# Merging the Silu and Softplus table sections of the ACT step schedule and moving the later steps of the software pipeline earlier

A Trainium2 kernel in raw Bass, reviewed for correctness before it was run.

## The reference

~~~python
import numpy as np
import jax
import jax.numpy as jnp
def _softmax(x, axis=-1):
    return jax.nn.softmax(x, axis=axis)
def _gelu(x):
    return jax.nn.gelu(x, approximate=True)
def _silu(x):
    return jax.nn.silu(x)
def _sigmoid(x):
    return jax.nn.sigmoid(x)
def _layernorm(x, axis=-1, eps=1e-05):
    m = jnp.mean(x, axis=axis, keepdims=True)
    v = jnp.var(x, axis=axis, keepdims=True)
    return (x - m) / jnp.sqrt(v + eps)
def _scatter_add(tgt, idx, src, axis=0):
    return tgt.at[idx].add(src)
def _segment_sum(src, seg, n):
    return jax.ops.segment_sum(src, seg, n)
kernel_name = 'mk_adaln_d1_jaxref_r8_e0be88'
def setup_inputs(seed: int=0):
    np.random.seed(seed)
    _w = jnp.asarray
    def _L0_attn_setup():
        import jax, jax.numpy as jnp
        import numpy as np
        D_MODEL = 128
        D_INNER = 2 * D_MODEL
        D_STATE = 16
        D_CONV = 4
        DT_RANK = D_MODEL // 16
        B, L = (2, 128)
        def _causal_depthwise_conv(u, conv_w, conv_b):
            K = conv_w.shape[-1]
            u = jnp.pad(u, ((0, 0), (0, 0), (K - 1, 0)))
            y = jax.lax.conv_general_dilated(u, conv_w, window_strides=(1,), padding='VALID', dimension_numbers=('NCH', 'OIH', 'NCH'), feature_group_count=u.shape[1])
            return y + conv_b[None, :, None]
        def _selective_scan(u, delta, A, Bm, Cm, D_skip):
            dA = jnp.exp(jnp.einsum('ble,en->blen', delta, A))
            dBu = jnp.einsum('ble,bln,ble->blen', delta, Bm, u)
            def step(h, inp):
                dA_t, dBu_t, C_t = inp
                h = dA_t * h + dBu_t
                y_t = jnp.einsum('ben,bn->be', h, C_t)
                return (h, y_t)
            h0 = jnp.zeros((u.shape[0], A.shape[0], A.shape[1]), dtype=u.dtype)
            xs = (jnp.swapaxes(dA, 0, 1), jnp.swapaxes(dBu, 0, 1), jnp.swapaxes(Cm, 0, 1))
            _, ys = jax.lax.scan(step, h0, xs)
            y = jnp.swapaxes(ys, 0, 1)
            return y + u * D_skip[None, None, :]
        key = jax.random.key(seed)
        ks = jax.random.split(key, 12)
        s = lambda fan_in: 1.0 / np.sqrt(fan_in)
        x = jax.random.normal(ks[0], (B, L, D_MODEL), dtype=jnp.float32)
        W_in = jax.random.normal(ks[1], (D_MODEL, 2 * D_INNER), dtype=jnp.float32) * s(D_MODEL)
        conv_w = jax.random.normal(ks[2], (D_INNER, 1, D_CONV), dtype=jnp.float32) * s(D_CONV)
        conv_b = jax.random.normal(ks[3], (D_INNER,), dtype=jnp.float32) * 0.02
        W_xp = jax.random.normal(ks[4], (D_INNER, DT_RANK + 2 * D_STATE), dtype=jnp.float32) * s(D_INNER)
        W_dt = jax.random.normal(ks[5], (DT_RANK, D_INNER), dtype=jnp.float32) * s(DT_RANK)
        dt = jnp.exp(jax.random.uniform(ks[6], (D_INNER,)) * (np.log(0.1) - np.log(0.001)) + np.log(0.001))
        dt_bias = dt + jnp.log(-jnp.expm1(-dt))
        A_log = jnp.log(jnp.broadcast_to(jnp.arange(1, D_STATE + 1, dtype=jnp.float32), (D_INNER, D_STATE)))
        D_skip = jnp.ones((D_INNER,), dtype=jnp.float32)
        W_out = jax.random.normal(ks[7], (D_INNER, D_MODEL), dtype=jnp.float32) * s(D_INNER)
        return {'x': x, 'W_in': W_in, 'conv_w': conv_w, 'conv_b': conv_b, 'W_xp': W_xp, 'W_dt': W_dt, 'dt_bias': dt_bias, 'A_log': A_log, 'D_skip': D_skip, 'W_out': W_out}
    _L0_attn_in = _L0_attn_setup()
    def _L0_ffn_setup():
        import jax, jax.numpy as jnp
        import numpy as np
        D_MODEL = 128
        DEPTH = 8
        M = 2 ** DEPTH
        N_INTERNAL = M - 1
        B, T = (8, 512)
        def _leaf_probs(gate):
            BT = gate.shape[0]
            lp = jnp.ones((BT, M), dtype=gate.dtype)
            for level in range(DEPTH):
                n = 2 ** level
                half = M // (2 * n)
                g = gate[:, n - 1:2 * n - 1]
                f = jnp.stack([1.0 - g, g], axis=-1)
                f = jnp.broadcast_to(f[..., None], (BT, n, 2, half))
                lp = lp * f.reshape(BT, M)
            return lp
        key = jax.random.key(seed)
        ks = jax.random.split(key, 7)
        x = jax.random.normal(ks[0], (B, T, D_MODEL), dtype=jnp.float32)
        Wq = jax.random.normal(ks[1], (D_MODEL, D_MODEL), dtype=jnp.float32) * 0.02
        routers = jax.random.normal(ks[2], (N_INTERNAL, D_MODEL), dtype=jnp.float32) * 0.02
        leaf_keys = jax.random.normal(ks[3], (M, D_MODEL), dtype=jnp.float32) * 0.02
        leaf_values = jax.random.normal(ks[4], (M, D_MODEL), dtype=jnp.float32) * 0.02
        Wout_w = jax.random.normal(ks[5], (D_MODEL, D_MODEL), dtype=jnp.float32) * 0.02
        Wout_b = jax.random.normal(ks[6], (D_MODEL,), dtype=jnp.float32) * 0.02
        return {'x': x, 'Wq': Wq, 'routers': routers, 'leaf_keys': leaf_keys, 'leaf_values': leaf_values, 'Wout_w': Wout_w, 'Wout_b': Wout_b}
    _L0_ffn_in = _L0_ffn_setup()
    _L0_c = _w((lambda *s: np.random.randn(*s).astype(np.float32) * 0.05)(2, 128))
    _L0_wmod = _w((lambda *s: np.random.randn(*s).astype(np.float32) * 0.05)(128, 6 * 128) * 128 ** (-0.5))
    _d = {'L0_attn_x': _L0_attn_in['x'], 'L0_attn_W_in': _L0_attn_in['W_in'], 'L0_attn_conv_w': _L0_attn_in['conv_w'], 'L0_attn_conv_b': _L0_attn_in['conv_b'], 'L0_attn_W_xp': _L0_attn_in['W_xp'], 'L0_attn_W_dt': _L0_attn_in['W_dt'], 'L0_attn_dt_bias': _L0_attn_in['dt_bias'], 'L0_attn_A_log': _L0_attn_in['A_log'], 'L0_attn_D_skip': _L0_attn_in['D_skip'], 'L0_attn_W_out': _L0_attn_in['W_out'], 'L0_ffn_Wq': _L0_ffn_in['Wq'], 'L0_ffn_routers': _L0_ffn_in['routers'], 'L0_ffn_leaf_keys': _L0_ffn_in['leaf_keys'], 'L0_ffn_leaf_values': _L0_ffn_in['leaf_values'], 'L0_ffn_Wout_w': _L0_ffn_in['Wout_w'], 'L0_ffn_Wout_b': _L0_ffn_in['Wout_b'], 'L0_c': _L0_c, 'L0_wmod': _L0_wmod}
    _x0 = _d['L0_attn_x']
    _d['L0_attn_x'] = jax.random.normal(jax.random.fold_in(jax.random.key(seed), 1), (2, 2048, 128), dtype=_x0.dtype)
    del _x0
    return _d
def reference(L0_attn_x, L0_attn_W_in, L0_attn_conv_w, L0_attn_conv_b, L0_attn_W_xp, L0_attn_W_dt, L0_attn_dt_bias, L0_attn_A_log, L0_attn_D_skip, L0_attn_W_out, L0_ffn_Wq, L0_ffn_routers, L0_ffn_leaf_keys, L0_ffn_leaf_values, L0_ffn_Wout_w, L0_ffn_Wout_b, L0_c, L0_wmod):
    def _L0_attn_ref(x, W_in, conv_w, conv_b, W_xp, W_dt, dt_bias, A_log, D_skip, W_out):
        import jax, jax.numpy as jnp
        import numpy as np
        D_MODEL = 128
        D_INNER = 2 * D_MODEL
        D_STATE = 16
        D_CONV = 4
        DT_RANK = D_MODEL // 16
        B, L = (2, 128)
        def _causal_depthwise_conv(u, conv_w, conv_b):
            K = conv_w.shape[-1]
            u = jnp.pad(u, ((0, 0), (0, 0), (K - 1, 0)))
            y = jax.lax.conv_general_dilated(u, conv_w, window_strides=(1,), padding='VALID', dimension_numbers=('NCH', 'OIH', 'NCH'), feature_group_count=u.shape[1])
            return y + conv_b[None, :, None]
        def _selective_scan(u, delta, A, Bm, Cm, D_skip):
            dA = jnp.exp(jnp.einsum('ble,en->blen', delta, A))
            dBu = jnp.einsum('ble,bln,ble->blen', delta, Bm, u)
            def step(h, inp):
                dA_t, dBu_t, C_t = inp
                h = dA_t * h + dBu_t
                y_t = jnp.einsum('ben,bn->be', h, C_t)
                return (h, y_t)
            h0 = jnp.zeros((u.shape[0], A.shape[0], A.shape[1]), dtype=u.dtype)
            xs = (jnp.swapaxes(dA, 0, 1), jnp.swapaxes(dBu, 0, 1), jnp.swapaxes(Cm, 0, 1))
            _, ys = jax.lax.scan(step, h0, xs)
            y = jnp.swapaxes(ys, 0, 1)
            return y + u * D_skip[None, None, :]
        xz = x @ W_in
        xp, z = jnp.split(xz, 2, axis=-1)
        u = _causal_depthwise_conv(jnp.swapaxes(xp, 1, 2), conv_w, conv_b)
        u = jax.nn.silu(jnp.swapaxes(u, 1, 2))
        x_dbl = u @ W_xp
        dt_r, Bm, Cm = jnp.split(x_dbl, [DT_RANK, DT_RANK + D_STATE], axis=-1)
        delta = jax.nn.softplus(dt_r @ W_dt + dt_bias)
        A = -jnp.exp(A_log)
        y = _selective_scan(u, delta, A, Bm, Cm, D_skip)
        y = y * jax.nn.silu(z)
        return y @ W_out
    def _L0_ffn_ref(x, Wq, routers, leaf_keys, leaf_values, Wout_w, Wout_b):
        import jax, jax.numpy as jnp
        import numpy as np
        D_MODEL = 128
        DEPTH = 8
        M = 2 ** DEPTH
        N_INTERNAL = M - 1
        B, T = (8, 512)
        def _leaf_probs(gate):
            BT = gate.shape[0]
            lp = jnp.ones((BT, M), dtype=gate.dtype)
            for level in range(DEPTH):
                n = 2 ** level
                half = M // (2 * n)
                g = gate[:, n - 1:2 * n - 1]
                f = jnp.stack([1.0 - g, g], axis=-1)
                f = jnp.broadcast_to(f[..., None], (BT, n, 2, half))
                lp = lp * f.reshape(BT, M)
            return lp
        Bv, Tv, d = x.shape
        q = jnp.einsum('btd,ed->bte', x, Wq)
        q_flat = q.reshape(Bv * Tv, d)
        gate = jax.nn.sigmoid(q_flat @ routers.T)
        leaf_prob = _leaf_probs(gate)
        ret = (leaf_prob @ leaf_values).reshape(Bv, Tv, d)
        return jnp.einsum('btd,ed->bte', ret, Wout_w) + Wout_b
    x = L0_attn_x
    mod = (_silu(L0_c) @ L0_wmod).reshape(L0_c.shape[0], 6, 1, -1)
    sa, ca, ga, sb, cb, gb = (mod[:, 0], mod[:, 1], mod[:, 2], mod[:, 3], mod[:, 4], mod[:, 5])
    ga = (2 * (ga >= 0) - 1) * jnp.maximum(jnp.abs(ga), 0.25)
    gb = (2 * (gb >= 0) - 1) * jnp.maximum(jnp.abs(gb), 0.25)
    h = _layernorm(x, axis=-1) * (1 + ca) + sa
    x = x + ga * _L0_attn_ref(h, L0_attn_W_in, L0_attn_conv_w, L0_attn_conv_b, L0_attn_W_xp, L0_attn_W_dt, L0_attn_dt_bias, L0_attn_A_log, L0_attn_D_skip, L0_attn_W_out)
    h = _layernorm(x, axis=-1) * (1 + cb) + sb
    x = x + gb * _L0_ffn_ref(h, L0_ffn_Wq, L0_ffn_routers, L0_ffn_leaf_keys, L0_ffn_leaf_values, L0_ffn_Wout_w, L0_ffn_Wout_b)
    return x
_drawn_inputs = setup_inputs
def setup_inputs(seed=0):
    import zlib
    import numpy as np
    out = dict(_drawn_inputs(seed))
    spreads = {'L0_attn_D_skip': (1.0, 0.6)}
    factors = {'L0_attn_conv_b': 8.0,
     'L0_attn_W_xp': 3.651,
     'L0_attn_W_dt': 7.571,
     'L0_attn_dt_bias': 6.864,
     'L0_attn_A_log': 7.46,
     'L0_ffn_Wq': 64.0,
     'L0_ffn_routers': 64.0,
     'L0_ffn_leaf_values': 64.0,
     'L0_ffn_Wout_w': 64.0,
     'L0_ffn_Wout_b': 64.0}
    for name, (base, spread) in spreads.items():
        noise = np.random.default_rng([zlib.crc32(name.encode()), seed]).standard_normal(out[name].shape)
        drawn = base * np.exp(spread * noise) if base else spread * noise
        out[name] = jnp.asarray(drawn.astype(out[name].dtype))
    for name, factor in factors.items():
        out[name] = (out[name] * factor).astype(out[name].dtype)
    return out
~~~

## The kernel before

This version passed the check below.

Parts that the change does not touch are left out, as marked.

~~~python
import math
import concourse.bass as bass
from concourse import mybir
from contextlib import ExitStack
def kernel_body(
    nc: bass.Bass,
    x: bass.AP,
    W_in: bass.AP,
    conv_w: bass.AP,
    conv_b: bass.AP,
    W_xp: bass.AP,
    W_dt: bass.AP,
    dt_bias: bass.AP,
    A_log: bass.AP,
    D_skip: bass.AP,
    W_out: bass.AP,
    Wq: bass.AP,
    routers: bass.AP,
    leaf_values: bass.AP,
    Wo: bass.AP,
    Wo_b: bass.AP,
    c: bass.AP,
    wmod: bass.AP,
    out: bass.AP,
):
    f32 = mybir.dt.float32
    bf16 = mybir.dt.bfloat16
    ALU = mybir.AluOpType
    ACT = mybir.ActivationFunctionType
    P = 128
    BATCH, L, DM = x.shape
    DI = W_out.shape[0]
    HALVES = DI // P
    R = W_dt.shape[0]
    N = (W_xp.shape[1] - R) // 2
    TAPS = conv_w.shape[2]
    HALO = TAPS - 1
    T = 512
    TILES = T // P
    CHUNKS = L // T
    GROUPS = BATCH * CHUNKS
    STEPS = N * HALVES
    K = GROUPS * STEPS
    NODES = routers.shape[0]
    LEAVES = leaf_values.shape[0]
    DEPTH = LEAVES.bit_length() - 1
    EPS = 1e-5
    GATE_MIN = 0.25
    QUARTERS = 4
    NQ = N // QUARTERS
    B_HI, C_ROW, B_MID, B_LO = 0, N, 64, 96
    PAIRS = K // HALVES
    RB, RY, RD, RH, RC, RW = 1, HALVES, 3, 4, 4, 4
    RM = {"f": 1, "t": 1}
    POOL_N = (2, 4, 7, 9, 12, 14)
    NB = len(POOL_N)
    AHEAD_POOL = 3
    AHEAD_EXP, AHEAD_FILL, AHEAD_DBU, LAG_SUM = 2, 3, 2, 5
    N_STATS, N_RSTD, N_OFF, N_XHAT = 19, 2, 3, 6
    F_SILU, F_SP, F_DU = 10, 17, (25, 26)
    F_HI, F_R1, F_MID, F_R2, F_LO = 21, 22, 23, 24, 25
    T_GATE, T_ADD, T_STATS, T_RSTD, T_OFF, T_XHAT = (4, 5), 12, 12, 19, 20, 24
    U_FIN = 24
    JOBS = {
        "f": {("xp", 0): (1, (0, 1)), ("xp", 1): (1, (3, 4)), ("z", 0): (1, (7,)), ("z", 1): (1, (8,)),
              ("dt", 0): (1, (11, 12)), ("xd", 0): (1, (18, 19)), ("tr", 0): (2, (28,))},
        "t": {("yt", 0): (-1, (6,)), ("yt", 1): (-1, (8,)), ("out", 0): (-1, (10,)), ("dt", 1): (1, (13, 14)),
              ("lp", 0): (-2, (19,)), ("lp", 1): (-2, (21,)), ("ff", 0): (-2, (23, 24)), ("tr", 0): (-1, (27,)),
              ("node", 0): (-1, (29,)), ("node", 1): (-1, (30,))},
    }
    BY_DVE = {"out", "ff"}
    FIRST_BY_HAND = {("f", "xp"): 1, ("f", "dt"): 1, ("t", "dt"): 1, ("f", "xd"): 1, ("f", "tr"): 2}
    Z_OF_0 = (29, 30)
    TR_OF_1 = STEPS - 1
    W_TURN, W_COPY, W_MUL, W_TAKE, W_SCALE = (3, 7), (5, 9), 10, 12, 20
    WARM_START = 9
    WARM_XHAT = 3
    FIRST, LAST = -1, GROUPS - 1
    BY_HAND = 2
    job_at, read_at, reads = {}, {"f": [], "t": []}, {}
    for side in JOBS:
        for g in range(FIRST, LAST + 1):
            for (name, part), (off, steps) in sorted(JOBS[side].items(), key=lambda job: job[1][1]):
                if FIRST_BY_HAND.get((side, name), 0) <= g + off < GROUPS:
                    job_at[side, name, part, g + off] = len(read_at[side])
                    by = "dve" if name in BY_DVE else "act"
                    reads[side, by] = reads.get((side, by), 0) + 1
                    read_at[side].append((side, by, reads[side, by]))
    ctx = ExitStack()
    with ctx:
        def sb(name, shape, dt=f32):
            return ctx.enter_context(nc.sbuf_tensor(name, shape, dt))
        def sem(name):
            return ctx.enter_context(nc.semaphore(name))
        ident = sb("ident", [P, P])
        sel = sb("sel", [P, N, P], bf16)
        ones = sb("ones", [P, P])
        idle = sb("idle", [P, T], bf16)
        neg_ident = sb("neg_ident", [P, P], bf16)
        half_col = sb("half_col", [P, 1])
        eps_col = sb("eps_col", [P, 1])
        w_in = sb("w_in", [P, 2 * DI])
        w_xp = sb("w_xp", [P, HALVES, P])
        w_dt = sb("w_dt", [R, DI])
        dtb = sb("dtb", [P, HALVES])
        w_xdt = sb("w_xdt", [P, HALVES, DI])
        w_out = sb("w_out", [P, HALVES, DM])
# ... lines 108 to 127 left out
        diag_d = sb("diag_d", [P, HALVES, P])
        xs = sb("xs", [P, GROUPS * TILES, DM])
        dbu = sb("dbu", [P, RW, HALVES, T])
        h = sb("h", [P, RH, HALVES, T])
# ... lines 132 to 135 left out
        zu = sb("zu", [P, 2, 2 * HALVES, T])
        delta = sb("delta", [P, 2, HALVES, T])
        du = sb("du", [P, 2, HALVES, T])
        b_parts = sb("b_parts", [P, 2, T], bf16)
        f_bn = sb("f_bn", [P, TILES, 6])
        f_mv = sb("f_mv", [P, TILES, 2])
        f_nm = sb("f_nm", [P, TILES])
        f_rs = sb("f_rs", [P, TILES])
        f_xhat = sb("f_xhat", [P, TILES, DM])
        f_hT = sb("f_hT", [P, HALO + T])
        xd = sb("xd", [P, T])
        yg = sb("yg", [P, HALVES, T])
        ygT = sb("ygT", [P, HALVES, T])
# ... lines 149 to 153 left out
        t_hT = sb("t_hT", [P, T])
        node_x = sb("node_x", [P, 2, T])
        node_s = sb("node_s", [P, 2, T])
        path = sb("path", [P, 2, P])
        probT = sb("probT", [P, 2, T])
# ... lines 159 to 164 left out
        w_mod = probT[:, :, :].rearrange("p a t -> p (a t)")[:, 0:6 * DM].rearrange("p (j d) -> p j d", j=6)
        gate_raw = node_s[:, 0, :].rearrange("p (b i d) -> p b i d", b=BATCH, i=2)
        gate_sgn = node_s[:, 1, :].rearrange("p (b i d) -> p b i d", b=BATCH, i=2)
        gate_abs = node_x[:, 0, :].rearrange("p (b i d) -> p b i d", b=BATCH, i=2)
        bb = [ctx.enter_context(nc.psum_tensor(f"bb{i}", [P, T], f32)) for i in range(RB)]
        yb = [ctx.enter_context(nc.psum_tensor(f"yb{i}", [P, T], f32)) for i in range(RY)]
        mb = {side: [ctx.enter_context(nc.psum_tensor(f"m{side}{i}", [P, T], f32)) for i in range(RM[side])]
              for side in RM}
        dA = [ctx.enter_context(nc.psum_tensor(f"dA{i}", [P, T], f32)) for i in range(RD)]
        bc_dram = nc.dram_tensor("bc_dram", [GROUPS, 2 * N, T], f32, kind="Internal").ap()
# ... lines 175 to 277 left out
        block = ctx.enter_context(nc.Block())
        def job(side, name, part, g):
            n = job_at[side, name, part, g]
            return n, mb[side][n % RM[side]]
# ... lines 282 to 285 left out
        def wait_read(eng, side, name, part, g):
            _, by, count = read_at[side][job_at[side, name, part, g]]
            eng.wait_ge(s_read[side, by], count)
        def wait_delta(eng, g, half):
            if g == 0:
                eng.wait_ge((s_d0, s_delta)[half], 1)
            else:
                wait_read(eng, "ft"[half], "dt", half, g)
        def wait_bank(eng, side, n):
            if n >= RM[side]:
                _, by, count = read_at[side][n - RM[side]]
                eng.wait_ge(s_read[side, by], count)
        def saves(pair):
            g, n = divmod(pair, N)
# ... lines 300 to 308 left out
        def _(sp):
# ... lines 310 to 347 left out
            for g in range(-1, LAST + 1):
                f, u = g + 1, g - 2
                if f < GROUPS:
                    if f:
                        wait_read(sp, "f", "xd", 0, f)
                    else:
                        sp.wait_ge(s_xdc, 1)
                    sp.dma_start(bc_dram[f, :, :], xd[B_HI:C_ROW + N, :]).then_inc(s_cst, 16)
                    sp.wait_ge(s_cst, 16 * (f + 1))
                    for n in range(N):
# ... lines 358 to 369 left out
                if u >= 0:
                    b, ch = divmod(u, CHUNKS)
                    wait_read(sp, "t", "ff", 0, u)
                    sp.dma_start(out[b, ch * T:(ch + 1) * T, :].rearrange("(i p) d -> p i d", p=P),
                                 xs[:, u * TILES:(u + 1) * TILES, :]).then_inc(s_out, 16)
# ... lines 375 to 381 left out
            store(GROUPS - 1, slice(TILES // 2, TILES), s_fin7, 2)
            sp.wait_ge(s_out, 16 * (GROUPS + 1))
        @block.gpsimd
        def _(pool):
# ... lines 386 to 445 left out
            pool.wait_ge(s_u0, 1)
            nc.gpsimd.tensor_tensor(du[:, 0, 0, :], delta[:, 0, 0, :], zu[:, 0, HALVES, :], ALU.mult).then_inc(s_du, 1)
            for g in range(-1, LAST + 1):
                m2, f, t, u = g + 2, g + 1, g - 1, g - 2
                front = 1 <= f < GROUPS
                for s in range(STEPS):
# ... lines 452 to 469 left out
                    if 0 <= g < GROUPS and s % HALVES == HALVES - 1 and g * N + s // HALVES < PAIRS - BY_HAND:
# ... lines 471 to 477 left out
                        nc.gpsimd.tensor_tensor(hc[:, pair % RC, :, :], h[:, pair % RH, :, :], c_rows[:, q, n % NQ, :].unsqueeze(1).broadcast_to([P, HALVES, T]),
                                                ALU.mult).then_inc(s_hc, 1)
                    if front and s in F_DU:
                        half = F_DU.index(s)
                        wait_delta(pool, f, half)
                        pool.wait_ge(s_silu, f + 1)
                        nc.gpsimd.tensor_tensor(du[:, f % 2, half, :], delta[:, f % 2, half, :],
                                                zu[:, f % 2, HALVES + half, :], ALU.mult).then_inc(s_du, 1)
        @block.scalar
        def _(act):
# ... lines 488 to 493 left out
            def rstd(g, mv, rs, nm, ready, done):
                act.wait_ge(ready, g + 1)
                chain(nc.scalar.activation(rs[:, :], mv[:, :, 1], ACT.Ln, bias=eps_col[:, :]))
                chain(nc.scalar.activation(rs[:, :], rs[:, :], ACT.Exp, scale=-0.5))
                nc.scalar.activation(nm[:, :], rs[:, :], ACT.Copy, scale=-1.0).then_inc(done, 1)
            def normalise(g, rs, nm, ready, count, xhat, done):
                act.wait_ge(ready, count)
                for i in range(TILES):
                    last = nc.scalar.activation(xhat[:, i, :], xs[:, g * TILES + i, :], ACT.Identity,
                                                scale=rs[:, i:i + 1], bias=nm[:, i:i + 1])
                last.then_inc(done, 1)
            def front_rstd(g):
                act.wait_ge(s_fvar, g + 1)
                chain(nc.scalar.activation(f_rs[:, :], f_mv[:, :, 1], ACT.Ln, bias=eps_col[:, :]))
                nc.scalar.activation(f_rs[:, :], f_rs[:, :], ACT.Exp, scale=-0.5).then_inc(s_frs, 1)
            def front_h(bank, done):
                act.wait_ge(s_halo, 1 + (done is s_h1))
                nc.scalar.activation(f_hT[:, HALO:HALO + T], bank[:, :], ACT.Identity, scale=mod_col[:, 1, 0:1],
                                     bias=mod_col[:, 0, 0:1]).then_inc(done, 1)
            def first_group():
                nc.scalar.preload_act_table_set("natural_log_exp_and_others")
                act.wait_ge(s_c, 16)
                nc.scalar.activation(c_e[:, :], c_col[:, :], ACT.Exp, scale=-1.0).then_inc(s_cexp, 1)
                act.wait_ge(s_const, 1)
                front_rstd(0)
# ... lines 519 to 524 left out
                front_rstd(1)
                nc.scalar.preload_act_table_set("silu_and_others")
                for half in range(HALVES):
                    act.wait_ge(s_xp0, half + 1)
                    nc.scalar.activation(zu[:, 0, HALVES + half, :], dA[1 + half][:, :], ACT.Silu,
                                         bias=cbias[:, half:half + 1]).then_inc((s_u0, s_silu)[half], 1)
                nc.scalar.preload_act_table_set("softplus")
                act.wait_ge(s_hi, 1)
                nc.scalar.activation(xd[:, :], mb["f"][0][:, :], ACT.Copy).then_inc(s_xdc, 1)
                for half in range(HALVES):
                    act.wait_ge(s_dt0, half + 1)
                    nc.scalar.activation(delta[:, 0, half, :], yb[half][:, :], ACT.Softplus,
                                         bias=dtb[:, half:half + 1]).then_inc((s_d0, s_delta)[half], 1)
                nc.scalar.preload_act_table_set("natural_log_exp_and_others")
            first_group()
            for g in range(FIRST, LAST + 1):
                m2, f, t, u = g + 2, g + 1, g - 1, g - 2
                norm, front, tail, leaf = 2 <= m2 < GROUPS, 1 <= f < GROUPS, 0 <= t < GROUPS, 0 <= u < GROUPS
                fb, tb = f // CHUNKS, t // CHUNKS
                for s in range(STEPS):
                    k = g * STEPS + s
                    ke = k + AHEAD_EXP
                    if 0 <= ke < K:
# ... lines 548 to 553 left out
                        if ke == 0:
                            act.wait_ge(s_aneg, 1)
                            act.wait_ge(s_wdt, 1)
                        nc.scalar.activation(dA[ke % RD][:, :], delta[:, ge % 2, half, :], ACT.Exp,
                                             scale=a_neg[:, half, n:n + 1]).then_inc(s_dA, 1)
                    if 0 < k < K and k % HALVES == 0 and saved(k // HALVES - 1):
                        pair = k // HALVES - 1
# ... lines 561 to 575 left out
                    if g == 0 and s == W_TAKE:
                        act.wait_ge(s_wmul, 1)
                        nc.scalar.activation(w_node[:, 0:1], mb["t"][0][:, 0:1], ACT.Copy, scale=-1.0)
                        nc.scalar.activation(w_node[:, 1:2 * P], mb["t"][0][:, 1:2 * P], ACT.Copy)
                        nc.scalar.activation(leaf_out[:, :, :],
                                             mb["t"][0][:, 2 * DM:4 * DM].rearrange("p (i d) -> p i d", d=DM),
                                             ACT.Copy).then_inc(s_wtake, 1)
                    if norm and s == N_RSTD:
                        rstd(m2, f_mv, f_rs, f_nm, s_fvar, s_frs)
                    if norm and s == N_XHAT:
                        if m2 > 2:
                            wait_job(act, "f", "tr", 0, m2 - 1)
                        normalise(m2, f_rs, f_nm, s_fnm, m2 - 1, f_xhat, s_fxh)
                    if norm and s == read_step("f", "tr", 0):
                        fb2 = m2 // CHUNKS
                        wait_job(act, "f", "z", 1, m2 - 1)
                        if m2 % CHUNKS:
                            nc.scalar.activation(f_hT[:, 0:HALO], f_hT[:, T:T + HALO], ACT.Copy).then_inc(s_halo, 1)
                        else:
                            nc.scalar.activation(f_hT[:, 0:HALO], zeros[:, :], ACT.Copy).then_inc(s_halo, 1)
                        wait_job(act, "f", "tr", 0, m2)
                        act.wait_ge(s_halo, m2 + 1)
                        nc.scalar.activation(f_hT[:, HALO:HALO + T], job("f", "tr", 0, m2)[1][:, :], ACT.Identity,
                                             scale=mod_col[:, 1, fb2:fb2 + 1],
                                             bias=mod_col[:, 0, fb2:fb2 + 1]).then_inc(s_read["f", "act"], 1)
                    for half in range(HALVES):
                        if front and s == read_step("f", "xp", half):
                            wait_job(act, "f", "xp", half, f)
                            nc.scalar.activation(zu[:, f % 2, HALVES + half, :], job("f", "xp", half, f)[1][:, :],
                                                 ACT.Identity,
                                                 bias=cbias[:, half:half + 1]).then_inc(s_read["f", "act"], 1)
                        if front and s == read_step("f", "z", half) or f == 0 and s == Z_OF_0[half] + 1:
                            wait_job(act, "f", "z", half, f)
                            if f >= 2:
                                act.wait_ge(s_gate, HALVES * (f - 2) + half + 1)
                            nc.scalar.activation(zu[:, f % 2, half, :], job("f", "z", half, f)[1][:, :],
                                                 ACT.Copy).then_inc(s_read["f", "act"], 1)
                    if front and s == F_SILU:
                        wait_read(act, "f", "xp", 1, f)
                        u_part = zu[:, f % 2, HALVES:, :]
                        nc.scalar.activation(u_part, u_part, ACT.Silu).then_inc(s_silu, 1)
                        for fz in (0, 1) if f == 1 else (f,):
                            wait_read(act, "f", "z", 1, fz)
                            z_part = zu[:, fz % 2, 0:HALVES, :]
                            nc.scalar.activation(z_part, z_part, ACT.Silu).then_inc(s_zsilu, 1)
                        nc.scalar.preload_act_table_set("natural_log_exp_and_others")
                    if front and s == read_step("f", "xd", 0):
                        wait_job(act, "f", "xd", 0, f)
                        if f:
                            act.wait_ge(s_cst, 16 * f)
                        xd_bank = job("f", "xd", 0, f)[1]
                        nc.scalar.activation(xd[:, :], xd_bank[:, :], ACT.Copy).then_inc(s_read["f", "act"], 1)
                    if front and s == F_HI:
                        nc.scalar.activation(b_parts[:, f % 2, :], xd_bank[:, :], ACT.Copy).then_inc(s_hi, 1)
                    if front and s == F_MID:
                        act.wait_ge(s_r1, f + 1)
                        nc.scalar.activation(b_parts[B_MID:P, f % 2, :], xd_bank[B_MID:P, :],
                                             ACT.Copy).then_inc(s_mid, 1)
                    if front and s == F_LO:
                        act.wait_ge(s_r2, f + 1)
                        nc.scalar.activation(b_parts[B_LO:P, f % 2, :], xd_bank[B_LO:P, :],
                                             ACT.Copy).then_inc(s_lo, 1)
                    if (front or leaf) and s == F_SP:
                        if front:
                            for half in range(HALVES):
                                side = "ft"[half]
                                wait_job(act, side, "dt", half, f)
                                nc.scalar.activation(delta[:, f % 2, half, :], job(side, "dt", half, f)[1][:, :],
                                                     ACT.Softplus, bias=dtb[:, half:half + 1]).then_inc(s_read[side, "act"], 1)
                        if leaf:
                            wait_read(act, "t", "node", 1, u)
                            if u:
                                wait_job(act, "t", "lp", 1, u - 1)
                            nc.scalar.activation(node_s[:, :, :], node_x[:, :, :], ACT.Softplus, scale=-1.0)
                            nc.scalar.activation(node_x[:, :, :], node_x[:, :, :], ACT.Softplus).then_inc(s_nsp, 1)
                        nc.scalar.preload_act_table_set("natural_log_exp_and_others")
                    if tail and s == T_RSTD:
                        rstd(t, t_mv, t_rs, t_nm, s_tvar, s_trs)
                    if tail and s == T_XHAT:
                        if t:
                            wait_job(act, "t", "tr", 0, t - 1)
                        normalise(t, t_rs, t_nm, s_tnm, t + 1, t_xhat, s_txh)
                    for half in range(HALVES):
                        if tail and s == read_step("t", "yt", half):
                            wait_job(act, "t", "yt", half, t)
                            nc.scalar.activation(ygT[:, half, :], job("t", "yt", half, t)[1][:, :],
                                                 ACT.Copy).then_inc(s_read["t", "act"], 1)
                    if tail and s == read_step("t", "tr", 0):
                        wait_job(act, "t", "tr", 0, t)
                        nc.scalar.activation(t_hT[:, :], job("t", "tr", 0, t)[1][:, :], ACT.Identity,
                                             scale=mod_col[:, 4, tb:tb + 1],
                                             bias=mod_col[:, 3, tb:tb + 1]).then_inc(s_read["t", "act"], 1)
                    for part in range(2):
                        if leaf and s == read_step("t", "lp", part):
                            wait_job(act, "t", "lp", part, u)
                            if u and part == 0:
                                wait_job(act, "t", "ff", 0, u - 1)
                            nc.scalar.activation(probT[:, part, :], job("t", "lp", part, u)[1][:, :], ACT.Exp,
                                                 scale=-1.0).then_inc(s_read["t", "act"], 1)
                        if tail and s == read_step("t", "node", part):
                            wait_job(act, "t", "node", part, t)
                            if t:
                                wait_job(act, "t", "lp", 1, t - 1)
                            nc.scalar.activation(node_x[:, part, :], job("t", "node", part, t)[1][:, :],
                                                 ACT.Copy).then_inc(s_read["t", "act"], 1)
            def last_group():
                t = GROUPS - 1
                wait_read(act, "t", "node", 1, t - 1)
                wait_job(act, "t", "lp", 1, t - 2)
                nc.scalar.activation(node_s[:, :, :], node_x[:, :, :], ACT.Softplus, scale=-1.0)
                nc.scalar.activation(node_x[:, :, :], node_x[:, :, :], ACT.Softplus).then_inc(s_nsp, 1)
                nc.scalar.preload_act_table_set("natural_log_exp_and_others")
                act.wait_ge(s_yt7, 1)
                nc.scalar.activation(ygT[:, 0, :], dA[0][:, :], ACT.Copy).then_inc(s_yc7[0], 1)
                act.wait_ge(s_tvar, t + 1)
                chain(nc.scalar.activation(t_rs[:, :], t_mv[:, :, 1], ACT.Ln, bias=eps_col[:, :]))
                nc.scalar.activation(t_rs[:, :], t_rs[:, :], ACT.Exp, scale=-0.5).then_inc(s_trs, 1)
                wait_job(act, "t", "ff", 0, t - 2)
                for part in range(2):
                    act.wait_ge(s_lp6, part + 1)
                    nc.scalar.activation(probT[:, part, :], (mb["f"][0], mb["t"][0])[part][:, :], ACT.Exp,
                                         scale=-1.0).then_inc(s_pr6, 1)
                nc.scalar.preload_act_table_set("softplus")
                for part in range(2):
                    act.wait_ge(s_node7, part + 1)
                    nc.scalar.activation(node_s[:, part, :], dA[part][:, :], ACT.Softplus, scale=-1.0)
                    nc.scalar.activation(node_x[:, part, :], dA[part][:, :], ACT.Softplus).then_inc(s_sp7, 1)
                nc.scalar.preload_act_table_set("natural_log_exp_and_others")
                for part in range(2):
                    act.wait_ge(s_lp7, part + 1)
                    nc.scalar.activation(ygT[:, part, :], (mb["f"][0], mb["t"][0])[part][:, :], ACT.Exp,
                                         scale=-1.0).then_inc(s_pr7, 1)
            last_group()
        @block.tensor
        def _(pe):
# ... lines 711 to 817 left out
            def product(g, side, name, part, piece, pieces):
# ... lines 819 to 828 left out
                elif name == "xp":
                    if piece == 0:
                        if g == 1:
                            pe.wait_ge(s_h1, 1)
                        else:
                            wait_read(pe, "f", "tr", 0, g)
                        pe.wait_ge(s_lo, g)
                    for tap in range(piece * TAPS // pieces, (piece + 1) * TAPS // pieces):
                        last = nc.tensor.matmul(bank[:, :], w_conv[:, tap, part * P:(part + 1) * P],
                                                f_hT[:, tap:tap + T], start=tap == 0, stop=tap == TAPS - 1)
                elif name == "z":
# ... lines 840 to 843 left out
                    else:
                        wait_read(pe, "f", "tr", 0, g)
                    for i in tiles:
                        last = nc.tensor.matmul(bank[:, i * P:(i + 1) * P],
# ... lines 848 to 881 left out
                elif name == "node":
                    wait_read(pe, "t", "tr", 0, g)
                    last = nc.tensor.matmul(bank[:, :], w_node[:, part * P:(part + 1) * P], t_hT[:, :],
                                            start=True, stop=True)
                elif name == "lp":
                    pe.wait_ge(s_nsp, g + 1)
                    if g == 0 and part == 0:
                        pe.wait_ge(s_path, 1)
                    last = leaf_sums(bank, part)
                else:
                    if piece == 0:
                        wait_read(pe, "t", "lp", 1, g)
                    for i in tiles:
                        dst = bank[:, i * P:(i + 1) * P]
# ... lines 896 to 927 left out
            for g in range(FIRST, LAST + 1):
                f = g + 1
                front = 1 <= f < GROUPS
                for s in range(STEPS):
# ... lines 932 to 954 left out
                    if front and s in (F_R1, F_R2):
                        if s == F_R1:
                            wait_read(pe, "f", "xd", 0, f)
                            pe.wait_ge(s_hi, f + 1)
                        else:
                            pe.wait_ge(s_mid, f + 1)
                        nc.tensor.matmul(job("f", "xd", 0, f)[1][:, :], neg_ident[:, :], b_parts[:, f % 2, :],
                                         start=False, stop=True,
                                         skip_group_check=True).then_inc(s_r1 if s == F_R1 else s_r2, 1)
                    if g == 0 and s in W_TURN:
                        weight_transposes(W_TURN.index(s))
                    if g == 0 and s == W_MUL:
                        weight_products()
            def last_group():
# ... lines 969 to 984 left out
                for i in range(TILES):
# ... lines 986 to 989 left out
                    if i % 2:
                        last.then_inc(s_out7, 1)
                pe.wait_ge(s_nsp, t)
                wait_read(pe, "t", "node", 1, t - 1)
                leaf_sums(bank_f, 0).then_inc(s_lp6, 1)
                leaf_sums(bank_t, 1).then_inc(s_lp6, 1)
# ... lines 996 to 1020 left out
        def _(dve):
# ... lines 1022 to 1027 left out
            v = nc.vector
            def stats(g, bn, mv, ready):
                for i in range(TILES):
                    last = v.bn_stats(bn[:, i, :], xs[:, g * TILES + i, :])
# ... lines 1032 to 1035 left out
            def front_normalise(g):
# ... lines 1037 to 1039 left out
                for i in range(TILES):
                    last = v.tensor_scalar(f_xhat[:, i, :], xs[:, g * TILES + i, :], f_mv[:, i, 0:1], f_rs[:, i:i + 1],
                                           ALU.subtract, ALU.mult)
                last.then_inc(s_fxh, 1)
# ... lines 1044 to 1064 left out
            def first_group():
                dve.wait_ge(s_x0, 16)
                stats(0, f_bn, f_mv, s_fvar)
                c_parts()
                front_normalise(0)
# ... lines 1070 to 1078 left out
                dve.wait_ge(s_x1, 16)
                stats(1, f_bn, f_mv, s_fvar)
                front_normalise(1)
                dve.wait_ge(s_aexp, 1)
# ... lines 1083 to 1098 left out
                dve.wait_ge(s_silu, 1)
                v.tensor_tensor(du[:, 0, 1, :], delta[:, 0, 1, :], zu[:, 0, HALVES + 1, :], ALU.mult).then_inc(s_du, 1)
            first_group()
            for g in range(FIRST, LAST + 1):
                m2, f, t, u = g + 2, g + 1, g - 1, g - 2
                norm, tail, leaf = 2 <= m2 < GROUPS, 0 <= t < GROUPS, 0 <= u < GROUPS
                for s in range(STEPS):
                    k = g * STEPS + s
                    if 0 <= k < K:
                        n, half = divmod(s, HALVES)
                        pair = k // HALVES
                        dve.wait_ge(s_dA, k + 1)
                        if half == 0:
                            if n in POOL_N:
                                dve.wait_ge(s_pdbu, by_pool(pair) + 1)
                            else:
                                dve.wait_ge(s_dbu, by_dve(pair) + 1)
                            if pair >= RH:
                                dve.wait_ge(s_hc, pair - RH + 1)
                                if saved(pair - RH):
                                    dve.wait_ge(s_save, saves(pair - RH) + 1)
                            if g % CHUNKS:
                                dve.wait_ge(s_save, saves(pair - N) + 1)
                        start = state[:, n, half:half + 1] if g % CHUNKS else 0.0
                        v.tensor_tensor_scan(h[:, pair % RH, half, :], dA[k % RD][:, :], dbu[:, pair % RW, half, :],
                                             start, ALU.mult, ALU.add).then_inc(s_scan, 1)
                    kd = k + AHEAD_DBU
                    if 0 <= kd < K and kd % HALVES == 0 and kd // HALVES % N not in POOL_N:
                        pair = kd // HALVES
                        gd, n = divmod(pair, N)
                        if n == 0:
                            dve.wait_ge(s_du, HALVES * (gd + 1))
                        mine = by_dve(pair)
                        dve.wait_ge(s_fill, mine + 1)
                        if pair >= RW:
                            dve.wait_ge(s_scan, HALVES * (pair - RW + 1))
                        v.tensor_tensor(dbu[:, pair % RW, :, :], du[:, gd % 2, :, :],
                                        bb[mine % RB][:, :].unsqueeze(1).broadcast_to([P, HALVES, T]),
                                        ALU.mult).then_inc(s_dbu, 1)
                    if 2 <= g + 3 < GROUPS and s == N_STATS:
                        dve.wait_ge(s_x, 16 * (GROUPS - 2))
                        if g >= 0:
                            dve.wait_ge(s_fnm, g + 1)
                        stats(g + 3, f_bn, f_mv, s_fvar)
                    if tail and s in T_GATE:
                        half = T_GATE.index(s)
                        hg = HALVES * t + half
                        dve.wait_ge(s_sum, t * STEPS + STEPS - HALVES + half + 1)
                        dve.wait_ge(s_zsilu, t + 1)
                        if t:
                            wait_job(dve, "t", "yt", half, t - 1)
                        else:
                            dve.wait_ge(s_wturn, 2)
                        v.tensor_tensor(yg[:, half, :], yb[hg % RY][:, :], zu[:, t % 2, half, :],
                                        ALU.mult).then_inc(s_gate, 1)
                    if tail and s == T_ADD:
                        wait_job(dve, "t", "out", 0, t)
                        x1 = xs[:, t * TILES:(t + 1) * TILES, :]
                        v.tensor_tensor(x1, job("t", "out", 0, t)[1][:, :].rearrange("p (i d) -> p i d", d=DM), x1,
                                        ALU.add).then_inc(s_read["t", "dve"], 1)
                    if tail and s == T_STATS:
                        wait_read(dve, "t", "out", 0, t)
                        stats(t, t_bn, t_mv, s_tvar)
                    if leaf and s == U_FIN:
                        wait_job(dve, "t", "ff", 0, u)
                        x1 = xs[:, u * TILES:(u + 1) * TILES, :]
                        v.tensor_tensor(x1, job("t", "ff", 0, u)[1][:, :].rearrange("p (i d) -> p i d", d=DM), x1,
                                        ALU.add).then_inc(s_read["t", "dve"], 1)
            def last_group():
                t = GROUPS - 1
                for half in range(HALVES):
                    for pair in range(PAIRS - BY_HAND, PAIRS):
                        n = pair % N
                        dve.wait_ge(s_scan, HALVES * pair + half + 1)
                        dve.wait_ge(s_sum, HALVES * (pair - RC + 1))
                        dve.wait_ge(s_cld[n // NQ], 16 * GROUPS)
                        v.tensor_tensor(hc[:, pair % RC, half, :], h[:, pair % RH, half, :],
                                        c_rows[:, n // NQ, n % NQ, :], ALU.mult).then_inc(s_dhc, 1)
# ... lines 1177 to 1190 left out
                dve.wait_ge(s_add7, 2)
                stats(t, t_bn, t_mv, s_tvar)
                dve.wait_ge(s_trs, t + 1)
                for i in range(TILES):
# ... lines 1195 to 1208 left out
_INS = ["L0_attn_x", "L0_attn_W_in", "L0_attn_conv_w", "L0_attn_conv_b", "L0_attn_W_xp", "L0_attn_W_dt",
        "L0_attn_dt_bias", "L0_attn_A_log", "L0_attn_D_skip", "L0_attn_W_out", "L0_ffn_Wq", "L0_ffn_routers",
        "L0_ffn_leaf_values", "L0_ffn_Wout_w", "L0_ffn_Wout_b", "L0_c", "L0_wmod"]
_OUTS = [((2, 2048, 128), "float32")]
def kernel(**inputs):
# ... lines 1214 to 1219 left out
    for name in _INS:
        a = _np.ascontiguousarray(inputs[name])
        arrays[f"in_{name}_dram"] = a
        args.append(nc.dram_tensor(f"in_{name}_dram", a.shape, _mybir.dt.from_np(a.dtype), kind="ExternalInput").ap())
    for i, (shape, dtype) in enumerate(_OUTS):
        dt = _mybir.dt.from_np(_np.dtype(dtype))
        args.append(nc.dram_tensor(f"out_{i}_dram", shape, dt, kind="ExternalOutput").ap())
    kernel_body(nc, *args)
# ... lines 1228 to 1231 left out
~~~

## The change

The kernel runs a software pipeline of 32 steps per group, and ScalarE changes its activation table at fixed steps. The change joins the Silu section (step 10) and the Softplus section (step 17) into one `F_TABLES` section at step 10. The Silu, the leaf Softplus and the delta Softplus then follow one another, with one return to `natural_log_exp_and_others` in each trip. The steps that depend on delta or the leaf Softplus (`xd`, the B split, `lp`, `ff`, `tr`, `node`, `du`) move earlier to use the freed slack. The layer-norm statistics are now taken in the same trip that uses them.

~~~diff
--- before.py
+++ after.py
@@ -55,19 +55,19 @@
     POOL_N = (2, 4, 7, 9, 12, 14)
     NB = len(POOL_N)
     AHEAD_POOL = 3
     AHEAD_EXP, AHEAD_FILL, AHEAD_DBU, LAG_SUM = 2, 3, 2, 5
-    N_STATS, N_RSTD, N_OFF, N_XHAT = 19, 2, 3, 6
-    F_SILU, F_SP, F_DU = 10, 17, (25, 26)
-    F_HI, F_R1, F_MID, F_R2, F_LO = 21, 22, 23, 24, 25
-    T_GATE, T_ADD, T_STATS, T_RSTD, T_OFF, T_XHAT = (4, 5), 12, 12, 19, 20, 24
-    U_FIN = 24
+    N_STATS, N_RSTD, N_OFF, N_XHAT = 12, 16, 17, 20
+    F_TABLES, F_DU = 10, (21, 22)
+    F_HI, F_R1, F_MID, F_R2, F_LO = 18, 19, 20, 21, 22
+    T_GATE, T_ADD, T_STATS, T_RSTD, T_OFF, T_XHAT = (4, 5), 12, 12, 13, 14, 18
+    U_FIN = 20
     JOBS = {
         "f": {("xp", 0): (1, (0, 1)), ("xp", 1): (1, (3, 4)), ("z", 0): (1, (7,)), ("z", 1): (1, (8,)),
-              ("dt", 0): (1, (11, 12)), ("xd", 0): (1, (18, 19)), ("tr", 0): (2, (28,))},
+              ("dt", 0): (1, (11, 12)), ("xd", 0): (1, (15, 16)), ("tr", 0): (2, (26,))},
         "t": {("yt", 0): (-1, (6,)), ("yt", 1): (-1, (8,)), ("out", 0): (-1, (10,)), ("dt", 1): (1, (13, 14)),
-              ("lp", 0): (-2, (19,)), ("lp", 1): (-2, (21,)), ("ff", 0): (-2, (23, 24)), ("tr", 0): (-1, (27,)),
-              ("node", 0): (-1, (29,)), ("node", 1): (-1, (30,))},
+              ("lp", 0): (-2, (15,)), ("lp", 1): (-2, (17,)), ("ff", 0): (-2, (19, 20)), ("tr", 0): (-1, (22,)),
+              ("node", 0): (-1, (25,)), ("node", 1): (-1, (27,))},
     }
     BY_DVE = {"out", "ff"}
     FIRST_BY_HAND = {("f", "xp"): 1, ("f", "dt"): 1, ("t", "dt"): 1, ("f", "xd"): 1, ("f", "tr"): 2}
     Z_OF_0 = (29, 30)
@@ -609,16 +609,29 @@
                             if f >= 2:
                                 act.wait_ge(s_gate, HALVES * (f - 2) + half + 1)
                             nc.scalar.activation(zu[:, f % 2, half, :], job("f", "z", half, f)[1][:, :],
                                                  ACT.Copy).then_inc(s_read["f", "act"], 1)
-                    if front and s == F_SILU:
+                    if front and s == F_TABLES:
                         wait_read(act, "f", "xp", 1, f)
                         u_part = zu[:, f % 2, HALVES:, :]
                         nc.scalar.activation(u_part, u_part, ACT.Silu).then_inc(s_silu, 1)
                         for fz in (0, 1) if f == 1 else (f,):
                             wait_read(act, "f", "z", 1, fz)
                             z_part = zu[:, fz % 2, 0:HALVES, :]
                             nc.scalar.activation(z_part, z_part, ACT.Silu).then_inc(s_zsilu, 1)
+                    if (front or leaf) and s == F_TABLES:
+                        if leaf:
+                            wait_read(act, "t", "node", 1, u)
+                            if u:
+                                wait_job(act, "t", "lp", 1, u - 1)
+                            nc.scalar.activation(node_s[:, :, :], node_x[:, :, :], ACT.Softplus, scale=-1.0)
+                            nc.scalar.activation(node_x[:, :, :], node_x[:, :, :], ACT.Softplus).then_inc(s_nsp, 1)
+                        if front:
+                            for half in range(HALVES):
+                                side = "ft"[half]
+                                wait_job(act, side, "dt", half, f)
+                                nc.scalar.activation(delta[:, f % 2, half, :], job(side, "dt", half, f)[1][:, :],
+                                                     ACT.Softplus, bias=dtb[:, half:half + 1]).then_inc(s_read[side, "act"], 1)
                         nc.scalar.preload_act_table_set("natural_log_exp_and_others")
                     if front and s == read_step("f", "xd", 0):
                         wait_job(act, "f", "xd", 0, f)
                         if f:
@@ -634,22 +647,8 @@
                     if front and s == F_LO:
                         act.wait_ge(s_r2, f + 1)
                         nc.scalar.activation(b_parts[B_LO:P, f % 2, :], xd_bank[B_LO:P, :],
                                              ACT.Copy).then_inc(s_lo, 1)
-                    if (front or leaf) and s == F_SP:
-                        if front:
-                            for half in range(HALVES):
-                                side = "ft"[half]
-                                wait_job(act, side, "dt", half, f)
-                                nc.scalar.activation(delta[:, f % 2, half, :], job(side, "dt", half, f)[1][:, :],
-                                                     ACT.Softplus, bias=dtb[:, half:half + 1]).then_inc(s_read[side, "act"], 1)
-                        if leaf:
-                            wait_read(act, "t", "node", 1, u)
-                            if u:
-                                wait_job(act, "t", "lp", 1, u - 1)
-                            nc.scalar.activation(node_s[:, :, :], node_x[:, :, :], ACT.Softplus, scale=-1.0)
-                            nc.scalar.activation(node_x[:, :, :], node_x[:, :, :], ACT.Softplus).then_inc(s_nsp, 1)
-                        nc.scalar.preload_act_table_set("natural_log_exp_and_others")
                     if tail and s == T_RSTD:
                         rstd(t, t_mv, t_rs, t_nm, s_tvar, s_trs)
                     if tail and s == T_XHAT:
                         if t:
@@ -1134,13 +1133,11 @@
                             dve.wait_ge(s_scan, HALVES * (pair - RW + 1))
                         v.tensor_tensor(dbu[:, pair % RW, :, :], du[:, gd % 2, :, :],
                                         bb[mine % RB][:, :].unsqueeze(1).broadcast_to([P, HALVES, T]),
                                         ALU.mult).then_inc(s_dbu, 1)
-                    if 2 <= g + 3 < GROUPS and s == N_STATS:
+                    if norm and s == N_STATS:
                         dve.wait_ge(s_x, 16 * (GROUPS - 2))
-                        if g >= 0:
-                            dve.wait_ge(s_fnm, g + 1)
-                        stats(g + 3, f_bn, f_mv, s_fvar)
+                        stats(m2, f_bn, f_mv, s_fvar)
                     if tail and s in T_GATE:
                         half = T_GATE.index(s)
                         hg = HALVES * t + half
                         dve.wait_ge(s_sum, t * STEPS + STEPS - HALVES + half + 1)
~~~

## The check

The check is the build for the chip, then a run in the instruction-level simulator with its race detector on. The run must end, and the outputs must be finite and agree with the reference within bounds. The ways it can end:

A. it passes
B. a data race: two accesses to the same memory (SBUF, PSUM or DRAM) that nothing orders, a PSUM bank conflict among them
C. a semaphore race: a wait that different increments can meet, or an increment or clear that is not ordered with a wait and can change what the wait sees
D. deadlock or hang: instructions wait on each other for ever, whether the build finds the cycle, the simulator stops, or the run times out
E. NaN or inf turns up in an output or on the way
F. wrong values: finite, but they differ from the reference by more than the check allows
G. a read of memory that was never written or still holds another tile's data, or an access out of bounds
H. the build refuses the kernel: no space, an operand or instruction that the hardware rules do not allow, or a check of the builder such as low-precision accumulation
I. the chip stops the program with an error

## The review, before the run

**ACT order against PE (riskiest).** The Softplus of delta used to sit at ACT step 17, after its PE jobs `("dt", 0)` at steps 11–12 and `("dt", 1)` at 13–14. It now sits at step 10. ACT therefore halts in step 10 at `wait_job(act, side, "dt", half, f)` until PE has passed step 14. Nothing PE needs up to step 14 may come from ACT after this point.

Steady trips (g ≥ 1):
- ACT has issued the exponentials up to step 12 (`AHEAD_EXP` = 2), so DVE can run scan 12 and reach `T_ADD` at step 12.
- `T_ADD` frees the t bank after `out`, so PE can write `dt 1` at 13.
- The fill at PE 13 (n = 8) needs the product for n = 6, done at DVE step 10. The sum at PE 14 is for step 9.
- The f bank was freed by the `z 1` read at ACT 9, and `s_silu` is raised before the Softplus. These trips progress.

Trip g = 0 is different. `f` = 1, so `front` holds and the block runs. The same trip prepares weights in the single t bank (`RM["t"]` = 1):
- PE calls `weight_products()` at `W_MUL` = 10.
- ACT reads `mb["t"][0]` into `w_node` and `leaf_out` at `W_TAKE` = 12, then raises `s_wtake`.
- `dt 1` of group 1 is the first tracked job of the t side: `FIRST_BY_HAND` is 1 for it, and the earlier t jobs have negative groups. Its n is 0, so `wait_bank` waits for nothing.
- PE therefore needs another wait before overwriting the bank at step 13. That line is not shown. The earlier version passed the race detector, and no fill, sum or Silu wait up to PE 13 implies ACT step 12, so a wait on `s_wtake` has to be there.

The cycle follows. ACT at g = 0, step 10 waits for `dt 1`. PE at step 13 waits for `s_wtake`. ACT raises `s_wtake` only at step 12. In the old order step 12 came before step 17, so the cycle was open. `W_TAKE` was not moved. DVE then starves at scan 13, whose exponential belongs to ACT step 11, and GpSimd and SP stop behind it. Without the PE wait, `dt 1` would overwrite the weight product before ACT takes it, so that case fails too.

**Statistics.** The `s_fnm` wait before `stats` was removed. GpSimd's read of `f_mv` for `m2 - 1` comes before ACT's `normalise` wait on `s_fnm` in the previous trip. Later ACT exponentials raise `s_dA`, which DVE has waited on by step 12. The order holds transitively. `s_fvar` reaches `m2 + 1` at DVE 12, before `N_RSTD` at ACT 16.

**Read counts.** The job order is unchanged on both sides. ACT reads f as xp, xp, z, z, dt, xd, tr, and t as yt, yt, dt, lp, lp, tr, node, node. Both match `read_at`.

**xd bank.** `F_HI`…`F_LO` are 18–22 and `tr` is at 26. The bank's read count covers only the first xd copy, so `tr` needs an `s_lo` order among the lines left out. The old schedule needed the same one.

**Leaf.** `node 1` of u was read in the previous trip at step 28. `s_nsp` is raised once per leaf, before `lp` at 15. The total by the tail is 7, as PE expects.

**delta and du.** Both are double-buffered by `f % 2`, and the readers of group f-2 have finished. `F_DU` (21, 22) precedes the first use for the next group.

**Tables, shapes, numerics.** Operands are unchanged. `natural_log_exp_and_others` returns after Softplus, including at g = 7, where only the leaf part runs.

**Least trust:** the `dt` waits under `F_TABLES` in trip g = 0, against `W_TAKE` at step 12.

A 4%, B 4%, C 1%, D 87%, E 0.5%, F 2%, G 0.5%, H 0.5%, I 0.5%.

Forecast: D.

## The result

The version deadlocked.

~~~text
DeadlockException: Deadlock detected!
simulate(): machine quiescent with 42 timeline(s) still parked — deadlock:
  core 0 I-103: parked on SemWait { wait: SyncWait { sync_type: semaphore, id: 147, ant_name: Some("f_product_read_by_act"), wait_mode: sem_ge_imm, wait_value: Some(8), wait_reg: None }, receive_overhead_ns: 0 }
  core 0 I-1160: parked on SemWait { wait: SyncWait { sync_type: semaphore, id: 146, ant_name: Some("t_product_done"), wait_mode: sem_ge_imm, wait_value: Some(1), wait_reg: None }, receive_overhead_ns: 8 }
  core 0 I-1161: parked on DeviceAcquire { device: Engine { engine: Activation, component: WAIT_STAGE }, role: OTHER, parts: DeviceParts { mask: 65535, mode: 0 } }
  core 0 I-1163: parked on DeviceAcquire { device: Engine { engine: Activation, component: WAIT_STAGE }, role: OTHER, parts: DeviceParts { mask: 65535, mode: 0 } }
  core 0 I-1165: parked on DeviceAcquire { device: Engine { engine: Activation, component: WAIT_STAGE }, role: OTHER, parts: DeviceParts { mask: 65535, mode: 0 } }
  core 0 I-1167: parked on DeviceAcquire { device: Engine { engine: Activation, component: WAIT_STAGE }, role: OTHER, parts: DeviceParts { mask: 65535, mode: 0 } }
  core 0 I-1169: parked on DeviceAcquire { device: Engine { engine: Activation, component: WAIT_STAGE }, role: OTHER, parts: DeviceParts { mask: 65535, mode: 0 } }
  core 0 I-1170: parked on DeviceAcquire { device: Engine { engine: Activation, component: WAIT_STAGE }, role: OTHER, parts: DeviceParts { mask: 65535, mode: 0 } }
  core 0 I-1171: parked on DeviceAcquire { device: Engine { engine: Activation, component: WAIT_STAGE }, role: OTHER, parts: DeviceParts { mask: 65535, mode: 0 } }
  core 0 I-1173: parked on DeviceAcquire { device: Engine { engine: Activation, component: WAIT_STAGE }, role: OTHER, parts: DeviceParts { mask: 65535, mode: 0 } }
  core 0 I-1181: parked on DeviceAcquire { device: Engine { engine: Activation, component: ISSUE_QUEUE }, role: OTHER, parts: DeviceParts { mask: 65535, mode: 0 } }
  core 0 I-2568: parked on DeviceAcquire { device: Engine { engine: PE, component: WAIT_STAGE }, role: OTHER, parts: DeviceParts { mask: 65535, mode: 0 } }
  core 0 I-2568: parked on SemWait { wait: SyncWait { sync_type: semaphore, id: 135, ant_name: Some("tail_products_copied"), wait_mode: sem_ge_imm, wait_value: Some(1), wait_reg: None }, receive_overhead_ns: 29 }
  core 0 I-2570: parked on DeviceAcquire { device: Engine { engine: PE, component: WAIT_STAGE }, role: OTHER, parts: DeviceParts { 
~~~

## The repair

A later version passed the same check. Against the failing version:

~~~diff
--- before.py
+++ after.py
@@ -66,19 +66,19 @@
               ("dt", 0): (1, (11, 12)), ("xd", 0): (1, (15, 16)), ("tr", 0): (2, (26,))},
         "t": {("yt", 0): (-1, (6,)), ("yt", 1): (-1, (8,)), ("out", 0): (-1, (10,)), ("dt", 1): (1, (13, 14)),
               ("lp", 0): (-2, (15,)), ("lp", 1): (-2, (17,)), ("ff", 0): (-2, (19, 20)), ("tr", 0): (-1, (22,)),
               ("node", 0): (-1, (25,)), ("node", 1): (-1, (27,))},
     }
     BY_DVE = {"out", "ff"}
     FIRST_BY_HAND = {("f", "xp"): 1, ("f", "dt"): 1, ("t", "dt"): 1, ("f", "xd"): 1, ("f", "tr"): 2}
     Z_OF_0 = (29, 30)
     TR_OF_1 = STEPS - 1
-    W_TURN, W_COPY, W_MUL, W_TAKE, W_SCALE = (3, 7), (5, 9), 10, 12, 20
+    W_TURN, W_COPY, W_MUL, W_TAKE, W_SCALE = (2, 5), (4, 7), 8, 9, 20
     WARM_START = 9
     WARM_XHAT = 3
     FIRST, LAST = -1, GROUPS - 1
     BY_HAND = 2
     job_at, read_at, reads = {}, {"f": [], "t": []}, {}
     for side in JOBS:
         for g in range(FIRST, LAST + 1):
             for (name, part), (off, steps) in sorted(JOBS[side].items(), key=lambda job: job[1][1]):
                 if FIRST_BY_HAND.get((side, name), 0) <= g + off < GROUPS:
~~~

## Why

The fault is a cross-engine cycle in trip `g = 0` between the merged `F_TABLES` section on ACT and the once-only weight preparation. Both use the single t bank (`RM = {"f": 1, "t": 1}`).

**ACT waits.** In trip 0, `f` = 1, so `front` holds. At `s == F_TABLES` = 10, ACT reaches `wait_job(act, side, "dt", half, f)`. For half 1 the side is t. `FIRST_BY_HAND` excludes `dt` of group 0, and every t job with a negative offset has a negative group up to this point. `dt 1` of group 1 is therefore job 0 of the t side, and its wait value is 1. The tool shows I-1160 parked on `t_product_done` with value 1, and only this job is met by that count. No lower-numbered ACT instruction is listed as parked, so the wait for `dt 0` on the f side had been met. PE had therefore finished the `dt 0` pieces of its steps 11 and 12.

**PE waits.** I-2568 is parked on `tail_products_copied` with value 1. PE reaches this after `dt 0` (ended at step 12) and before `dt 1` ends (steps 13 and 14). In the printed code, the ACT increment that fits is `.then_inc(s_wtake, 1)`, after the copies of `mb["t"][0]` into `w_node` and `leaf_out`. It sits under `s == W_TAKE`, with `W_TAKE` = 12.

**The order.** ACT's waiter is at step 10, and its holder, `dt 1`, ends at PE step 14. PE's waiter comes before that holder, and its own holder is ACT step 12, two steps after the place where ACT is stopped. Neither can move. Before the change, the Softplus of delta stood at `F_SP` = 17. ACT passed `W_TAKE` first, and the chain had no cycle.

**A victim.** I-103 waits for `f_product_read_by_act` at 8. The f reads count as follows:
- two z reads of group 0 in trip -1;
- then xp, xp, z, z, dt, xd in trip 0.

The eighth is `xd` of group 1, which matches `wait_read(sp, "f", "xd", 0, f)` at `f` = 1. ACT performs that read after the section in which it is stuck. The ACT entries from I-1161 on queue behind I-1160.

**The repair.** The printed hunk changes only the `W_` constants. `W_TAKE` becomes 9, which places the raise of `s_wtake` before ACT's wait at step 10. That breaks the cycle and cures the fault; the waits and the merged section stay as they were. `W_MUL` = 8 keeps the products ahead of the take. `W_TURN` = (2, 5) and `W_COPY` = (4, 7) keep the earlier stages ahead of the products. `W_SCALE` is unchanged. The other schedule moves and the dropped `s_fnm` wait remain in a version that passed, so they do not deadlock by themselves.

**Not settled.** The definition of `tail_products_copied` and PE's wait line are left out, so equating that semaphore with `s_wtake` is an inference. It rests on the name, the count, the position and the repair. The evidence does not show whether every moved constant was needed. Moving `W_TAKE` alone to 10 might suffice, because its block stands before `F_TABLES` within a step (not run).

## On a chip

The same program would hang on a chip. The waits are real semaphore waits in the kernel, and the Trainium skill page "Debugging Trainium Hangs" lists an unsatisfiable set of semaphore waits as a cause of kernel hangs. "PSUM — Partial Sum Buffer" in the Trainium skill says that ScalarE's queue is strict FIFO and that matmuls start in program order, so neither engine could step past its wait; no chip run is shown.

## The review in hindsight

The forecast was right, and the cause matches the tool's message. The deciding step was leaving the steady trips and testing trip `g = 0`, where the review found that "ACT raises `s_wtake` only at step 12" while the new wait stands at step 10. It also deduced PE's unprinted wait from the shared t bank and the earlier pass. The tool shows PE parked on `tail_products_copied`, which fits.

One small flaw is in the description of the stall: "GpSimd and SP stop behind it" follows a clause about DVE. The parked `f_product_read_by_act` wait at 8 is SP's wait for `xd` of group 1. SP is therefore held directly by ACT, not through DVE's scans.

## What to carry to other kernels

When a wait moves to an earlier step of an in-order engine, list what that engine does between the new place and the old one, and ask whether the awaited producer needs any of it. Do this for each kind of trip, including trips with once-only setup work: here the steady trips held, and trip 0 closed the cycle. A single bank shared by setup work and pipeline jobs ties their steps together, so moving one schedule constant calls for a check of every other constant that uses the bank.
